# A change to a kernel

A Trainium2 kernel in raw Bass. Each change is traced through the code before it is run; then its result is given, and at the end why.

## The inputs

From the reference program:

~~~python
kernel_name = 'mk_early_fusion_d1_tok_img512_r4_66f2b7'
~~~

The reference program's inputs, by name, type and shape:

~~~text
x: float32 [32, 128, 50, 3]
txt: float32 [32, 128, 128]
L0_tok_W0: float32 [3, 64]
L0_tok_as0: float32 [4, 16]
L0_tok_ad0: float32 [4, 16]
L0_tok_bg0: float32 [64]
L0_tok_R0: float32 [3, 64]
L0_tok_g0: float32 [64]
L0_tok_b0: float32 [64]
L0_tok_W1: float32 [64, 128]
L0_tok_as1: float32 [4, 32]
L0_tok_ad1: float32 [4, 32]
L0_tok_bg1: float32 [128]
L0_tok_R1: float32 [64, 128]
L0_tok_g1: float32 [128]
L0_tok_b1: float32 [128]
L0_tok_W2: float32 [128, 64]
L0_tok_as2: float32 [4, 16]
L0_tok_ad2: float32 [4, 16]
L0_tok_bg2: float32 [64]
L0_tok_R2: float32 [128, 64]
L0_tok_g2: float32 [64]
L0_tok_b2: float32 [64]
L0_tok_fpW: float32 [3200, 128]
L0_tok_fpb: float32 [128]
L0_tok_fng: float32 [128]
L0_tok_fnb: float32 [128]
L0_tok_edge_index: int32 [2, 148]
L0_attn_w_k1: float32 [128, 128]
L0_attn_w_k2: float32 [128, 128]
L0_attn_w_v1: float32 [128, 128]
L0_attn_w_v2: float32 [128, 128]
L0_attn_w_q1: float32 [128, 128]
L0_attn_w_q2: float32 [128, 128]
L0_attn_conv_k_w: float32 [128, 1, 4]
L0_attn_conv_k_b: float32 [128]
L0_attn_conv_v_w: float32 [128, 1, 4]
L0_attn_conv_v_b: float32 [128]
L0_attn_conv_q_w: float32 [128, 1, 4]
L0_attn_conv_q_b: float32 [128]
L0_attn_gate_d_w: float32 [128, 128]
L0_attn_gate_d_b: float32 [128]
L0_attn_gate_lr_w: float32 [128, 128]
L0_attn_gate_lr_b: float32 [128]
L0_attn_gate_m_w: float32 [128, 128]
L0_attn_gate_m_b: float32 [128]
L0_attn_w_out: float32 [128, 128]
L0_attn_mem_w1: float32 [256, 128]
L0_attn_mem_w2: float32 [128, 256]
L0_attn_mom1: float32 [256, 128]
L0_attn_mom2: float32 [128, 256]
L0_ffn_router_w: float32 [8, 128]
L0_ffn_w1: float32 [8, 512, 128]
L0_ffn_b1: float32 [8, 512]
L0_ffn_w2: float32 [8, 128, 512]
L0_ffn_b2: float32 [8, 128]
~~~

## The kernel

This version passes the check below. Parts that the changes do not touch are left out, as marked.

~~~python
import math
import numpy as np
import concourse.bass as bass
from concourse import mybir
from contextlib import ExitStack
G, J, DIN = 4096, 50, 3
HEADS = 4
F0, F1, F2 = 64, 128, 64
P = 128
GH = 2
STEPS = G // (P * GH)
J_EDGES = 2 * (J - 1) + J
CJ = 4
NCH = (J + CJ - 1) // CJ
# ... lines 15 to 18 left out
NG = (NCH + 3) // 4
NT0 = 4 * (NG - 1) + J - CJ * CJ * (NG - 1)
NT = [NT0, GH * NCH, NCH]
T0 = [0, NT0, NT0 + GH * NCH]
TASKS = NT0 + 3 * NCH
AGG = 3 * NCH
PAIRS = [(n + 1) // 2 for n in NT]
P0 = [0, PAIRS[0], PAIRS[0] + PAIRS[1]]
NPAIR = sum(PAIRS)
BATCHES = [(n + 3) // 4 for n in NT]
# ... lines 29 to 32 left out
SQT = TASKS - (NT0 + 1) // 2
SQP = (NT0 + 1) // 2
# ... lines 35 to 51 left out
def build(nc, A, out):
# ... lines 53 to 55 left out
    with ctx:
# ... lines 57 to 128 left out
        S = R[:, 0:NS12].rearrange("p (a j r) -> p a j r", a=GH, r=SW)
# ... lines 130 to 171 left out
            return at.rearrange("p (k a n) -> p k a n", k=3, a=GH)
        def score_rows(l):
            o = y0 + NCH * P if l == 1 else z0 - 3 * NCOL
            return (X2f if l == 1 else X1)[:, o:o + 3 * NCOL].rearrange("p (g n) -> p g n", g=3)
        SQ = sb("SQ", [P, SQN, NCOL])
        EH = J_EDGES // 2
        EN = SQ[0:EH, 1, 0:4]
        HOT_S = SQ[0:EH, 0, 0:2 * J].rearrange("e (t j) -> e t j", t=2)
        HOT_D = SQ[0:EH, 0, 2 * J:2 * J + 2 * JP].rearrange("e (t j) -> e t j", t=2)
        CHAIN = SQ[0:J, 2, 0:J]
        CN = R[:, NS12:NS12 + J * JP // 2].bitcast(bf16).rearrange("p (j i) -> p j i", j=J)
        other = sb("other", [P, 1])
        flag = sb("flag", [P, 1], i32)
        g0 = NS12 + J * JP // 2 + 8
        GM, GD, GW, GR = (R[:, g0 + k * N4:g0 + (k + 1) * N4] for k in range(4))
        GK = SQ[:, 0, 2 * P:2 * P + JP]
        XJ = SQ[:, 1, 0:2 * P].rearrange("p (g n) -> p g n", g=GH)
        HG = SQ[:, 0, 0:2 * P].rearrange("p (g n) -> p g n", g=GH)
        GY = X1[:, 0:GH * J * 12].rearrange("p (g j r) -> p g j r", g=GH, r=12)
        GT4 = X1[:, GH * J * 12:GH * J * 12 + J * 12].rearrange("p (j h d) -> p j h d", h=HEADS, d=DIN)
        NVR = CJ * VR
        VW = TA[:, 1, :]
        VB = TA[:, 0, 0:NVR]
        RV = TB[:, 0:NVR]
        RN = DX[:, 0, 0:NVR]
        RG = DX[:, 1, 0:CJ * RR // 2].bitcast(bf16).rearrange("p (q k n) -> p q k n", q=CJ, k=3)
        RP = TB[0:RR, P:P + NCOL // 2].bitcast(bf16)
        mhalf = sb("mhalf", [P, 1])
        carrier = sb("carrier", [P, 3])
        spare = sb("spare", [P, 3])
        HN = sb("HN", [P, 4, P])
        Ho = sb("Ho", [P, 4, P])
        st = sb("st", [P, 4, 6])
        mv = sb("mv", [P, 4, 2])
        rs, rv, rt = sb("rs", [P, 4]), sb("rv", [P, 4]), sb("rt", [P, 4])
        XT2 = sb("XT2", [P, TOK])
        router = sb("router", [P, 4 * 32])
        LG, PB, top, gtmp = (router[:, k:k + 32].rearrange("p (t e) -> p t e", t=4) for k in range(0, 128, 32))
        mx4 = sb("mx4", [P, 4])
        den4 = sb("den4", [P, 4])
        tix = sb("tix", [P, 4, 8], u32)
        gw = sb("gw", [P, 4, 2])
        gate, tif = LG, PB
        HD = SQ[:, 2:2 + MT, :]
        banks = ctx.enter_context(nc.psum_tensor("bank", [P, 8, NCOL], fp32))
        bank = [banks[:, i, :] for i in range(8)]
        bD, bV = bank[0], bank[5]
        bA = [[bank[1], bank[2]], [bank[6], bank[7]]]
        bZ = [bank[3], bank[4]]
        bZ0 = [bank[6], bank[7], bank[3], bank[4]]
        bR = [banks[:, 1:3, :], banks[:, 6:8, :]]
        def score_copies(l, b):
            if b == 3:
                return [(S[:, :, J - 1:J + 1, :], bank[3][:, 0:4 * SW].rearrange("p (i g r) -> p g i r", i=2, g=GH))]
            o, t = 1 + 16 * b, bank[(6, 7, 4)[b]]
            if l == 1:
                return [(S[:, :, o:o + 16, :],
                         t.rearrange("p (j x) -> p j x", x=32)[:, :, 0:GH * SW].rearrange("p j (g r) -> p g j r", g=GH))]
            t = t.rearrange("p (j g c r) -> p g c j r", j=CJ, g=GH, c=4)
            return [(S[:, gh, o:o + 16, :].rearrange("p (c j) r -> p c j r", j=CJ), t[:, gh, :, :, 0:SW])
                    for gh in range(GH)]
        X1c = X1[:, 0:(NG - 1) * CJ * NCOL].rearrange("p (c x) -> p c x", x=NCOL)
        def out0(n):
            g, j, nc_ = task0(n)
            if nc_ == 1:
                return X1[:, (CJ * (NCH - 1) + j) * P:(CJ * (NCH - 1) + j + 1) * P].unsqueeze(1)
            return X1c[:, CJ * g:CJ * g + CJ, j * P:j * P + P]
        def pair_out(l, m):
            if l == 0:
                g, j, nc_ = task0(2 * m)
                if nc_ == 1:
                    o = (CJ * (NCH - 1) + j) * P
                    return X1[:, o:o + 2 * P]
                return X1c[:, CJ * g:CJ * g + CJ, j * P:j * P + 2 * P]
            if l == 1:
                o = m * NCOL
                return X2[:, :, o:o + joints(m) * P]
            o, e = 2 * m * NCOL, min(2 * (m + 1) * NCOL, J * P)
            return X1[:, o:e]
        def expert_bank(e):
# ... lines 252 to 258 stand in the diff
        c_early = sem("c_early")
        c_loaded = sem("c_loaded")
        raw_ok = sem("raw_ok")
        setup_ps = sem("setup_ps")
        setup_sb = sem("setup_sb")
        seeded = sem("seeded")
        x0_in = sem("x0_in")
        txt_in = sem("txt_in")
        sr_ps = sem("sr_ps")
        sr_sb = sem("sr_sb")
        s_ps = sem("s_ps")
        s_sb = sem("s_sb")
        f_ok = sem("f_ok")
        f0_ok = sem("f0_ok")
        exp_ok = sem("exp_ok")
        parts_ok = sem("parts_ok")
        at_ps = sem("at_ps")
        at_act = sem("at_act")
        dd_ok = sem("dd_ok")
        mu_ok = sem("mu_ok")
        mu_ps = sem("mu_ps")
        mu_sb = sem("mu_sb")
        zt_ok = sem("zt_ok")
        s_ok = sem("s_ok")
        y_pad = sem("y_pad")
        y_ok = sem("y_ok")
        yt_ps = sem("yt_ps")
        yt_sb = sem("yt_sb")
        a_ps = sem("a_ps")
        d_ps = sem("d_ps")
        d_sb = sem("d_sb")
        t_ok = sem("t_ok")
        z_ps = sem("z_ps")
        zs_ok = sem("zs_ok")
        sq_ok = sem("sq_ok")
        v_ps = sem("v_ps")
        vw_sb = sem("vw_sb")
        vt_ps = sem("vt_ps")
        rg_ok = sem("rg_ok")
        rg_ps = sem("rg_ps")
        rp_ok = sem("rp_ok")
        r_ps = sem("r_ps")
        u_ok = sem("u_ok")
        x_ok = sem("x_ok")
        dx_ok = sem("dx_ok")
        fp_ps = sem("fp_ps")
        h_ok = sem("h_ok")
        xt_ps = sem("xt_ps")
        xt_sb = sem("xt_sb")
        q1_ps = sem("q1_ps")
        q1_sb = sem("q1_sb")
        q2_ps = sem("q2_ps")
        q2_sb = sem("q2_sb")
        cv_ok = sem("cv_ok")
        cs_ok = sem("cs_ok")
        ss_ps = sem("ss_ps")
        nr_ok = sem("nr_ok")
        hf_ok = sem("hf_ok")
        sqp_ok = sem("sqp_ok")
        e0_ok = sem("e0_ok")
        q_pad = sem("q_pad")
        q1_th = sem("q1_th")
        qd_th = sem("qd_th")
        qd_ok = sem("qd_ok")
        mh_th = sem("mh_th")
        pool_link = sem("pool_link")
        nb_ps = sem("nb_ps")
        kn_ok = sem("kn_ok")
        mh_ps = sem("mh_ps")
        mh_sb = sem("mh_sb")
        rt_ps = sem("rt_ps")
        rt_sb = sem("rt_sb")
        o_ps = sem("o_ps")
        ho_ok = sem("ho_ok")
        an_ok = sem("an_ok")
        hc_ok = sem("hc_ok")
        lg_ps = sem("lg_ps")
        lgm_ok = sem("lgm_ok")
        rexp_ok = sem("rexp_ok")
        gate_ok = sem("gate_ok")
# ... lines 339 to 341 left out
        hid_ps = sem("hid_ps")
        hid_sb = sem("hid_sb")
        eo_ps = sem("eo_ps")
        acc_ok = sem("acc_ok")
# ... lines 346 to 366 left out
        def _(sp):
            for primed in (g_use, y_ok, ho_ok, eo_ps, d_ps, acc_ok, hid_sb, t_ok, stored):
# ... lines 369 to 412 left out
        def _(pool):
# ... lines 414 to 459 left out
            def squares_0(s):
                for n in range(0, NT0, 2):
# ... lines 462 to 476 left out
            def difference_1(s, c):
                n, o = joints(c) * P, c * NCOL
                pool.wait_ge(d_ps, s * AGG + (GH * (c - 1) + 1 if c >= 2 else 1))
# ... lines 480 to 484 left out
            def take_behind(s, l, n):
                c, gh = task(l, n)
                k, cols, o = T0[l] - NT0 + n, joints(c) * P, c * NCOL
                pool.wait_ge(zt_ok, s * AGG + k + 1)
                dst = X2[:, gh, o:o + cols] if l == 1 else X1[:, o:o + cols]
                TT(dst, dst, TQ[:, k % 3, 0:cols], ALU.subtract).then_inc(zs_ok, 1)
            def layer_1(s):
# ... lines 492 to 496 left out
                for n in range(NT[1]):
# ... lines 498 to 507 left out
            def iteration(s, nxt):
# ... lines 509 to 514 left out
                for n in range(NT[2]):
# ... lines 516 to 544 left out
        def _(pe):
# ... lines 546 to 578 left out
            def neighbours_any(s, l):
                nt = NT[l]
# ... lines 581 to 638 left out
            def variance(s, l, i):
                base = T0[l]
                tasks = range(4 * i, min(4 * i + 4, NT[l]))
# ... lines 642 to 644 left out
                else:
                    pe.wait_ge(sq_ok, s * SQT + NT0 // 2 + base - NT0 + tasks[-1] + 1)
                for n in tasks:
                    q, cols = n % 4, width(l, n)
                    v = V1[:, VR - 1 - i:2 * VR - 1 - i] if l == 1 else V2[:, VR - 2 - 2 * i:2 * VR - 2 - 2 * i]
                    last = mm(bV[32 * q:32 * q + 32, 0:cols], v, SQ[:, n % SQN, 0:cols],
                              start=(i == 0), stop=(n + 4 >= NT[l]), skip_group_check=True)
# ... lines 652 to 673 left out
            def spread_rstd(s, l, m):
                if m >= 2:
                    pe.wait_ge(u_ok, s * NPAIR + P0[l] + m - 1)
                for n in range(2 * m, min(2 * m + 2, NT[l])):
# ... lines 678 to 755 left out
            def product_d(s, l, n):
                c, gh = task(l, n)
                k, cols = T0[l] - NT0 + n, joints(c) * P
                o = c * NCOL
                if k > 0:
                    pe.wait_ge(d_sb, s * AGG + k)
# ... lines 762 to 769 left out
            def spread_alpha(s, l, n):
                c, gh = task(l, n)
                k, cols = T0[l] - NT0 + n, joints(c) * P
                if k >= 2:
                    pe.wait_ge(t_ok, s * AGG + k)
# ... lines 775 to 779 left out
                    else:
                        for g in range(GH):
                            last = mm(b[64 * g:64 * g + 64, 0:cols], sel2[:, c % JS, :],
                                      AT[:, sign, g, o:o + cols], start=True, stop=True)
                last.then_inc(a_ps, 1)
            def own(s, l, n, chain):
                c, gh = task(l, n)
                k, cols = T0[l] + n, joints(c) * P
                o = c * NCOL
                z = bZ[k % 2]
                if chain:
                    if n >= 2:
                        pe.wait_ge(zt_ok, s * AGG + k - NT0 - 1)
                else:
                    pe.wait_ge(zs_ok, s * TASKS + k - 1)
                    if k - NT0 >= 2:
                        pe.wait_ge(sq_ok, s * SQT + NT0 // 2 + k - NT0 - 1)
                if l == 1:
                    mm(z[:, 0:cols], WR1[64 * gh:64 * gh + 64, :], X1[64 * gh:64 * gh + 64, o:o + cols],
                       start=True, stop=False)
                else:
                    for g in range(GH):
                        mm(z[64 * g:64 * g + 64, 0:cols], WR2[:], X2[:, g, o:o + cols], start=True, stop=False,
                           skip_group_check=True)
            def minus_mean(s, l, n):
                c, gh = task(l, n)
                k, cols = T0[l] + n, joints(c) * P
                if n == 0:
                    pe.wait_ge(mu_sb, s * 2 + l)
                for g in range(GH):
                    t = slice(64 * g, 64 * g + MR)
                    if l == 1 and g == gh:
                        last = mm(bZ[k % 2][:, 0:cols], selm[t, c:c + 1].to_broadcast([MR, P]), MB[0][t, 0:cols],
                                  start=False, stop=True)
                    elif l == 2:
                        last = mm(bZ[k % 2][64 * g:64 * g + 64, 0:cols], selm[t, c:c + 1].to_broadcast([MR, F2]),
                                  MB[1][t, 0:cols], start=False, stop=True, skip_group_check=True)
                last.then_inc(z_ps, 1)
            def plus_neighbours(s, l, n):
                c, gh = task(l, n)
                k, cols = T0[l] + n, joints(c) * P
                pe.wait_ge(t_ok, s * AGG + k - NT0 + 2)
                mm(bZ[k % 2][:, 0:cols], (C1 if l == 1 else C2)[:], TA[:, (k - NT0) % 2, 0:cols],
                   start=False, stop=True, skip_group_check=(l == 2)).then_inc(z_ps, 1)
            def graph_layer_any(s, l):
                for n in range(NT[l] + 1):
                    if n < NT[l]:
                        own(s, l, n, False)
                        plus_neighbours(s, l, n)
                    if n > 3 and n % 4 == 0 or n == NT[l]:
                        variance(s, l, (n - 1) // 4)
            def graph_layer(s, l, tail, moe):
                e = 0 if l == 1 else 4
                if l == 1:
                    product_d(s, l, 0)
                alphas_ready(s, l)
                for n in range(NT[l]):
                    if l == 2 and n == 1 and tail:
                        added(s - 1, 3)
                    early = l == 2 and n > 0
                    if early and n + 1 < NT[l]:
                        product_d(s, l, n + 1)
                    spread_alpha(s, l, n)
                    if not early and n + 1 < NT[l]:
                        product_d(s, l, n + 1)
                    if n == 0:
                        mean_rows(s, l)
                        if l == 1 and moe:
                            added(s - 2, 7)
                    own(s, l, n, True)
                    minus_mean(s, l, n)
                    if l == 1 and n == 5 and tail:
                        token_columns(s - 1, bank[5])
                    if l == 1 and n == 7 and tail:
                        token_logits(s - 1)
                    if l == 1 and n == 9 and tail:
                        pe.wait_ge(lgm_ok, s)
                        variance(s, l, 0)
                    elif n % 4 == 3 and n >= 7 and not (n == 7 and l == 1 and tail):
                        variance(s, l, n // 4 - 1)
# ... lines 860 to 871 stand in the diff
                columns_of(Xn, b)
            def token_logits(t):
                pe.wait_ge(xt_sb, t * 2 + 2)
                for q in range(4):
                    last = mm(bank[5][:, 8 * q:8 * q + 8], XT2[:, q * P:q * P + P], rw[:], start=True, stop=True)
                last.then_inc(lg_ps, 1)
# ... lines 878 to 884 stand in the diff
                b = bank[expert_bank(e)]
                for m in units:
                    k = e * MT + m
                    pe.wait_ge(hid_sb, t * E * MT + k + 2)
                    for q in range(4):
                        last = mm(b[:, q * P:q * P + P], HD[:, m, q * P:q * P + P], w2[:, k * P:k * P + P],
                                  start=(m == 0 and q == 0), stop=(m == MT - 1), skip_group_check=True)
                if MT - 1 in units:
                    last.then_inc(eo_ps, 1)
            def added(t, e):
                pe.wait_ge(acc_ok, t * E + e + 2)
            def hidden_done(t, e):
                pe.wait_ge(hid_sb, t * E * MT + e * MT + MT + 1)
            def gate_rows(t):
                pe.wait_ge(gate_ok, t + 1)
                for q in range(4):
                    last = nc.tensor.transpose(bank[5][0:E, q * P:q * P + P], gate[:, q, :], ident)
                last.then_inc(gt_ps, 1)
            def expert_bias(t):
                pe.wait_ge(gt_sb, t + 1)
                for q in range(4):
                    last = mm(bank[5][:, q * P:q * P + P], GT[0:E, q * P:q * P + P], b2, start=True, stop=True)
                last.then_inc(bo_ps, 1)
            def columns_of(xn, b):
                for q in range(4):
                    last = nc.tensor.transpose(b[:, q * P:q * P + P], xn[:, q, :], ident[:])
                last.then_inc(xt_ps, 1)
            def window(w, main, tail, moe):
                t = w - 1
                if main:
                    pe.wait_ge(yt_sb, w * 4 + 4)
                    for n in range(NT0):
                        if n == 2 and tail:
                            pe.wait_ge(hf_ok, t + 1)
                        own_0(w, n)
                        if n in (3, 7):
                            keep_warm(3, bank[0])
                        if n % 4 == 1 and n >= 5:
                            keep_warm(2 if n == 5 else 5, bank[0])
                            variance(w, 0, n // 4 - 1)
                    variance(w, 0, BATCHES[0] - 1)
                    if moe:
                        up(t - 1, 5, (0,))
                    variance_rows(w, 0)
                if tail:
                    pe.wait_ge(h_ok, t + 1)
                    columns_of(Xn, bank[1])
                    pe.wait_ge(xt_sb, t * 2 + 1)
                    mm(bank[2][:], wq1[:], XT[:], start=True, stop=True).then_inc(q1_ps, 1)
                if moe:
                    up(t - 1, 5, (1,) if main else (0, 1))
                if main:
                    if not moe:
                        keep_warm(8, bank[3])
                    rstd_rows(w, 0)
                if tail:
                    pe.wait_ge(q1_sb, t + 1)
                    mm(bank[1][:], wq2[:], Q1, start=True, stop=True).then_inc(q2_ps, 1)
                if moe:
                    up(t - 1, 5, (2, 3))
                    if not main:
                        down(t - 1, 5)
                if main:
                    pe.wait_ge(rp_ok, w * 3 + 1)
                if tail:
                    pe.wait_ge(q2_sb, t + 1)
                for m in range(PAIRS[0] + 2) if main else ():
                    if moe and m == 1:
                        down(t - 1, 5, (0, 1))
                        hidden_done(t - 1, 5)
                    if moe and m == 2:
                        down(t - 1, 5, (2, 3))
                    if moe and m in (3, 4):
                        keep_warm(2, bank[0])
                    if m < PAIRS[0]:
                        spread_rstd(w, 0, m)
                    if m in (3, 5, 7):
                        scores(w, 0, (m - 3) // 2)
                    if m == 5 and tail:
                        key_norms(t)
                if tail:
                    if not main:
                        if moe:
                            up(t - 1, 6, (0, 1))
                        key_norms(t)
                        if moe:
                            up(t - 1, 6, (2, 3))
                    pe.wait_ge(nr_ok, t + 1)
                    for q in range(4):
                        last = mm(bank[0][:, q * P:q * P + P], rs[:, q:q + 1].to_broadcast([P, P]), ident,
                                  start=True, stop=True)
                    last.then_inc(nb_ps, 1)
                if main:
                    score_columns(w, 1)
                if tail:
                    pe.wait_ge(kn_ok, t + 1)
                    if moe:
                        added(t - 1, 5)
                    for m in range(2):
                        mm(bank[5 * m][:], mw1[:, m * P:m * P + P], KN, start=True, stop=True).then_inc(mh_ps, 1)
                if moe and main:
                    up(t - 1, 6)
                    up(t - 1, 7, (0, 1))
                    scores_taken(w, 1)
                    down(t - 1, 6)
                elif moe:
                    down(t - 1, 6, (0, 1))
                if tail:
                    pe.wait_ge(mh_sb, t * 2 + 2)
                    for m in range(2):
                        last = mm(bank[0][:], mw2[:, m * P:m * P + P], MH[:, m, :], start=(m == 0), stop=(m == 1))
                    last.then_inc(rt_ps, 1)
                if moe and main:
                    up(t - 1, 7, (2, 3))
                elif moe:
                    down(t - 1, 6, (2, 3))
                if tail:
                    pe.wait_ge(rt_sb, t + 1)
                    for q in range(4):
                        last = mm(bank[5][:, q * P:q * P + P], RT[:, q * P:q * P + P], wout[:], start=True, stop=True)
                    last.then_inc(o_ps, 1)
                if moe and not main:
                    up(t - 1, 7)
                if moe:
                    down(t - 1, 7, (0, 1))
                if main and tail:
                    if moe:
                        pe.wait_ge(hid_sb, t * E * MT + 1)
                    alpha_parts(w, 1, 0 if moe else 12)
                if moe:
                    down(t - 1, 7, (2, 3))
                if tail and not main:
                    token_columns(t, bank[5])
                    token_logits(t)
            def key_norms(t):
                pe.wait_ge(cs_ok, t + 1)
                for q in range(4):
                    last = mm(bank[0][:, q:q + 1], QS[:, q * P:q * P + P], one[:], start=True, stop=True)
                last.then_inc(ss_ps, 1)
            def experts(t):
                pe.wait_ge(lgm_ok, t + 1)
                for e in range(E):
                    if e == 2:
                        added(t, 1)
# ... lines 1029 to 1038 stand in the diff
                t = s - 1
# ... lines 1040 to 1057 stand in the diff
                        added(t, 0)
                    if m == 9 and tail:
                        hidden_done(t, 1)
                    if m >= 5 and m % 4 in (1, 2):
                        scores(s, 1, m // 4 * 2 - 2 + (m + 3) % 4)
                    if tail and 3 <= m < 7:
                        up(t, 1, (m - 3,))
                    if tail and 7 <= m < 11:
                        down(t, 1, (m - 7,))
                product_d(s, 2, 0)
                if tail:
                    added(t, 1)
                    gate_rows(t)
                score_columns(s, 2)
                if tail:
                    up(t, 2)
                    scores_taken(s, 2)
                    up(t, 3, (0, 1))
                    down(t, 2)
                    expert_bias(t)
                    up(t, 3, (2, 3))
                    pe.wait_ge(f_ok, s * 6 + 4)
                    down(t, 3, (0, 1))
                    hidden_done(t, 3)
                alpha_parts(s, 2, 0 if tail else 30)
                if tail:
                    down(t, 3, (2, 3))
# ... lines 1085 to 1103 stand in the diff
                    if m < PAIRS[2]:
                        spread_rstd(s, 2, m)
                    if tail and m == 5:
                        added(t, 4)
                    if m >= 2:
                        projection(s, m - 2)
                    if m == 5 and nxt:
                        pe.wait_ge(y_ok, s + 3)
                        pose_rows(s + 1, (0, 1))
                    if m == 7 and nxt:
                        pose_rows(s + 1, (2, 3))
                window(s + 1, nxt, True, tail)
            def step_any(s):
                pe.wait_ge(y_ok, s + 2)
                pose_rows(s, range(4))
                window(s, True, False, False)
                for l in (1, 2):
                    if l == 2:
                        score_columns(s, 2)
                    neighbours_any(s, l)
                    graph_layer_any(s, l)
                    variance_rows(s, l)
                    rstd_rows(s, l)
                    pe.wait_ge(rp_ok, s * 3 + l + 1)
                    for m in range(PAIRS[l] + 2):
                        if m < PAIRS[l]:
                            spread_rstd(s, l, m)
                        if m >= 2 and l == 2:
                            projection(s, m - 2)
                        if m >= 5 and l == 1 and m % 4 in (1, 2):
                            scores(s, l, m // 4 * 2 - 2 + (m + 3) % 4)
                window(s + 1, False, True, False)
                experts(s)
                added(s, 7)
            pe.wait_ge(flag_ok, 1)
            graph = pe.value_load(flag[0:1, 0:1])
            with pe.If(graph == 0):
                keep_warm(40, bank[7])
                pe.wait_ge(y_ok, 2)
                pose_rows(0, range(4))
                pe.wait_ge(c_loaded, 16 * NLATE)
                window(0, True, False, False)
                alpha_parts(0, 1, 12)
                iteration(0, False, False, True)
                for s in range(1, STEPS - 1):
                    iteration(s, True, True, True)
                iteration(STEPS - 1, True, True, False)
                experts(STEPS - 1)
            with pe.If(graph != 0):
                pe.wait_ge(c_loaded, 16 * NLATE)
                edge_counts()
                with pe.Fori(0, STEPS) as s:
                    step_any(s)
        @block.scalar
        def _(act):
            A_ = nc.scalar.activation
            act.wait_ge(setup_ps, 1)
            A_(W0bd[:], bank[3][:, 0:P], ACT.Copy)
            A_(sel1[:].rearrange("p j f -> p (j f)"), sel1f[:], ACT.Copy)
            A_(sel2[:].rearrange("p j f -> p (j f)"), sel2f[:], ACT.Copy)
            for part in range(3):
                r = slice(VR * part, VR * part + VR)
                A_(oh[r, :], ident[r, r], ACT.Copy)
            A_(one[:], ones[:, 0:1], ACT.Copy)
            A_(identb[:], ident[:], ACT.Copy).then_inc(setup_sb, 1)
            def softmax_any(s, l):
                for again in range(2):
                    with act.Fori(0, J) as jp:
                        if l == 1 and again:
                            A_(XJ[:, 0, :], X1[:, bass.ds(jp * P, P)], ACT.Copy).then_inc(g_xj, 1)
                        if l == 2 and again:
                            A_(XJ, X2[:, :, bass.ds(jp * P, P)], ACT.Copy).then_inc(g_xj, 1)
                        act.wait_ge(ge_in, ((s * 3 + l) * 2 + again) * J + jp + 1)
                        A_(GW, GW, ACT.Exp).then_inc(ge_out, 1)
                        if l and again:
                            act.wait_ge(g_tp, (s * 2 + (l - 1)) * J + jp + 1)
                            for gh in range(GH):
                                A_(AT[:, 0, gh, :], bank[gh][0:AR, :].bitcast(bf16), ACT.Copy)
                            if l == 1:
                                A_(HG[:, 0, :], bank[6][:, 0:P], ACT.Copy)
# ... lines 1184 to 1201 left out
                act.wait_ge(z_ps, s * TASKS + n + 1)
                z = bZ0[n % 4][:, 0:cols].rearrange("p (c t) -> p c t", t=P)
                A_(out0(n), z, ACT.Copy).then_inc(zs_ok, 1)
                if n % 2:
                    if n >= SQN:
                        act.wait_ge(v_ps, s * NBATCH + (n - SQN) // 4 + 1)
                    A_(SQ[:, n % SQN, 0:cols], bZ0[n % 4][:, 0:cols], ACT.Square).then_inc(sq_ok, 1)
            def variance_out(s, l):
                act.wait_ge(v_ps, s * NBATCH + B0[l] + BATCHES[l])
                A_(VW, bV[:], ACT.Copy).then_inc(vw_sb, 1)
            def rstd_out(s, l):
                act.wait_ge(rg_ps, s * 3 + l + 1)
                A_(RP[:], bank[0][0:RR, 0:NCOL // 2].bitcast(bf16), ACT.Copy).then_inc(rp_ok, 1)
            def gelu(s, l, m):
                act.wait_ge(u_ok, s * NPAIR + P0[l] + m + 1)
                dst = pair_out(l, m)
                A_(dst, dst, ACT.Gelu, bias=v(f"b{l}"), scale=v(f"g{l}")).then_inc(x_ok, 1)
            def score_bank(s, l, b):
                act.wait_ge(sr_ps, s * 6 + 3 * l - 2 + b)
                A_(score_rows(l)[:, b, :], bank[(3, 4, 3)[b]][:], ACT.Copy).then_inc(sr_sb, 1)
            def scores_out(s, l, gates=None):
                score_bank(s, l, 2)
                if gates is not None:
                    gate_out(gates)
                for b in (0, 2):
                    act.wait_ge(s_ps, s * 8 + 4 * l - 3 + b)
                    for dst, src in score_copies(l, b):
                        last = A_(dst, src, ACT.Copy)
                last.then_inc(s_sb, 1)
            def alphas_out(s, l):
                for k in range(4):
                    act.wait_ge(at_ps, s * 8 + 4 * (l - 1) + k + 1)
                    A_(AT[:, k // 2, k % 2, :], alpha_bank(l, k)[0:AR, :].bitcast(bf16), ACT.Copy).then_inc(at_act, 1)
            def mean_columns(s, l):
                act.wait_ge(mu_ps, s * 2 + l)
                for gh in range(GH):
                    t = slice(64 * gh, 64 * gh + MR)
                    last = A_(MB[l - 1][t, :], alpha_bank(l, 3)[t, 0:NCOL // 2].bitcast(bf16), ACT.Copy)
                last.then_inc(mu_sb, 1)
            def take_d(s, l, n):
                c, gh = task(l, n)
                k, cols = T0[l] - NT0 + n, joints(c) * P
                act.wait_ge(d_ps, s * AGG + k + 2)
                if l == 1:
                    if n >= 2:
                        act.wait_ge(t_ok, s * AGG + k)
                    o = P + c % 2 * NCOL
                    last = A_(DR[:, gh, o:o + cols], bD[:, 0:cols], ACT.Copy)
                    if c % 2:
                        last = A_(DR[:, gh, 0:P], bD[:, cols - P:cols], ACT.Copy)
                    last.then_inc(d_sb, 1)
                else:
                    if n >= 3:
                        act.wait_ge(t_ok, s * AGG + k - 1)
                    A_(HS[:, c % 3 * NCOL:c % 3 * NCOL + cols], bD[:, 0:cols], ACT.Copy).then_inc(d_sb, 1)
            def square_any(s, l, n):
                c, gh = task(l, n)
                k, cols = T0[l] + n, joints(c) * P
                act.wait_ge(z_ps, s * TASKS + k + 1)
                if n >= SQN:
                    act.wait_ge(v_ps, s * NBATCH + B0[l] + (n - SQN) // 4 + 1)
                bias = bgc[:, l - 1:l]
                o = c * NCOL
                dst = X2[:, gh, o:o + cols] if l == 1 else X1[:, o:o + cols]
                A_(dst, bZ[k % 2][:, 0:cols], ACT.Identity, bias=bias).then_inc(zs_ok, 1)
                A_(SQ[:, n % SQN, 0:cols], bZ[k % 2][:, 0:cols], ACT.Square, bias=bias).then_inc(sq_ok, 1)
            def square(s, l, n):
                c, gh = task(l, n)
                cols, o = joints(c) * P, c * NCOL
                act.wait_ge(zs_ok, s * TASKS + T0[l] + n + 1)
                if n >= SQN:
                    act.wait_ge(v_ps, s * NBATCH + B0[l] + (n - SQN) // 4 + 1)
                z = X2[:, gh, o:o + cols] if l == 1 else X1[:, o:o + cols]
                A_(SQ[:, n % SQN, 0:cols], z, ACT.Square).then_inc(sq_ok, 1)
            def graph_layer(s, l, tail, moe):
                take_d(s, l, 0)
                for n in range(NT[l] + 3):
                    if n + 1 < NT[l]:
                        take_d(s, l, n + 1)
                    if n == 0:
# ... lines 1282 to 1291 stand in the diff
                        token_weights(s - 1)
                    if l == 1 and n == 13:
                        A_(carrier[:, 2:3], mhalf[:], ACT.Gelu)
            def attention_norm(t, part):
                act.wait_ge(an_ok, t + 1)
                if part == 1:
                    act.wait_ge(hc_ok, t + 1)
                for k in range(4):
                    if part == 0:
                        last = A_(Xn[:, k, :], HN[:, k, :], ACT.Identity, bias=mv[:, k, 0:1], scale=-1.0)
                    else:
                        last = A_(Xn[:, k, :], Xn[:, k, :], ACT.Copy, scale=rs[:, k:k + 1])
                last.then_inc(ho_ok if part else hc_ok, 1)
            def token_columns(t):
                act.wait_ge(xt_ps, t * 2 + 2)
                A_(XT2[:], bank[5][:], ACT.Copy, scale=-1.0).then_inc(xt_sb, 1)
            def token_weights(t):
                act.wait_ge(lgm_ok, t + 1)
                A_(LG[:].rearrange("p t e -> p (t e)"), LG[:].rearrange("p t e -> p (t e)"), ACT.Exp)\
                    .then_inc(rexp_ok, 1)
            def hidden(t, e, units=range(MT)):
                if 0 in units:
                    act.wait_ge(eo_ps, t * E + e + 1)
                if units == (0,) and e in (0, 4):
                    act.wait_ge(v_ps, (t + 1) * NBATCH + B0[2 if e else 1] + BATCHES[2 if e else 1] - 1)
                for m in units:
                    k = e * MT + m
                    act.wait_ge(hid_ps, t * E * MT + k + 1)
                    A_(HD[:, m, :], hidden_bank(e, m), ACT.Gelu, bias=vec[:, FB1 + k:FB1 + k + 1]).then_inc(hid_sb, 1)
            def gate_out(t):
                act.wait_ge(gt_ps, t + 1)
                A_(GT[0:E, :], bank[5][0:E, :], ACT.Copy).then_inc(gt_sb, 1)
            def key_squares(t):
                act.wait_ge(qd_ok, t + 1)
                A_(QS, QD, ACT.Square).then_inc(cs_ok, 1)
            def window(w, main, tail, moe):
                t = w - 1
                for n in range(NT0) if main else ():
                    take_0(w, n)
                if main:
                    variance_out(w, 0)
                    if not tail:
                        A_(carrier[:, 2:3], mhalf[:], ACT.Gelu)
                if tail:
                    act.wait_ge(xt_ps, t * 2 + 1)
                    A_(XT, bank[1][:], ACT.Copy).then_inc(xt_sb, 1)
                    act.wait_ge(q1_ps, t + 1)
                    A_(QD, bank[2][:], ACT.Tanh, scale=0.5).then_inc(q1_th, 1)
                if moe:
                    hidden(t - 1, 5, (0, 1))
                if main:
                    rstd_out(w, 0)
                if tail:
                    act.wait_ge(q2_ps, t + 1)
                    A_(QC[:, :, 3:], bank[1][:].rearrange("p (b t) -> p b t", b=GH), ACT.Copy, scale=0.5)\
                        .then_inc(q2_sb, 1)
                if moe:
                    hidden(t - 1, 5, (2, 3))
                if tail:
                    act.wait_ge(cv_ok, t + 1)
                    A_(QS, QD, ACT.Tanh, scale=0.5).then_inc(qd_th, 1)
                for m in range(PAIRS[0]) if main else ():
                    gelu(w, 0, m)
                    if m == 2 and tail:
                        key_squares(t)
                    if m in (3, 6):
                        score_bank(w, 1, m // 6)
                if tail and not main:
                    key_squares(t)
                if moe and not main:
                    hidden(t - 1, 6)
                if main:
                    scores_out(w, 1)
                if tail:
                    for m in range(2):
                        act.wait_ge(mh_ps, t * 2 + m + 1)
                        A_(MH[:, m, :], bank[5 * m][:], ACT.Tanh, scale=0.5).then_inc(mh_th, 1)
                if moe and main:
                    hidden(t - 1, 6)
                if main and tail:
# ... lines 1372 to 1434 left out
            def step_any(s):
# ... lines 1436 to 1438 left out
                for l in (1, 2):
# ... lines 1440 to 1442 left out
                    for n in range(NT[l]):
# ... lines 1444 to 1473 left out
        def _(dve):
# ... lines 1475 to 1645 left out
            def attend_any(s, l):
# ... lines 1647 to 1713 left out
                nt = NT[l]
# ... lines 1715 to 1761 left out
            def neighbours_any(s, l, n):
                c, gh = task(l, n)
                k, cols = T0[l] - NT0 + n, joints(c) * P
                if k >= 2:
                    dve.wait_ge(z_ps, s * TASKS + NT0 + k - 1)
                o = c * NCOL
                dst = X2[:, gh, o:o + cols] if l == 1 else X1[:, o:o + cols]
                nc.vector.tensor_copy(TA[:, k % 2, 0:cols], dst).then_inc(t_ok, 1)
            def joint_differences(s, n):
                k, cols = T0[2] - NT0 + n, joints(n) * P
                o, h = P + n % 2 * NCOL, n % 3 * NCOL
                dve.wait_ge(t_ok, s * AGG + k + 1)
                dve.wait_ge(d_sb, s * AGG + T0[2] - NT0 + min(n + 2, NCH))
# ... lines 1775 to 1789 left out
            def neighbours(s, l, n):
                c, gh = task(l, n)
                k, cols = T0[l] - NT0 + n, joints(c) * P
# ... lines 1793 to 1796 left out
                else:
                    ring = DR[:, gh, :]
                    dve.wait_ge(d_sb, s * AGG + k + 1)
                    if c == 0:
                        link(nc.vector.memset(ring[:, 0:P], 0.0))
                dve.wait_ge(a_ps, s * AGG + k + 1)
                if k >= 3:
                    dve.wait_ge(zs_ok, s * TASKS + NT0 + k - 2)
                if s or k:
                    dve.wait_ge(zt_ok, s * AGG + k)
                behind = ring[:, c % 2 * NCOL:c % 2 * NCOL + cols]
                both = bass.AP(behind.tensor, behind.offset, [behind.ap[0], [P, 2], [1, cols]])
                TT(TQ[:, k % 3:4:3 - k % 3, 0:cols], bR[k % 2][:, :, 0:cols], both, ALU.mult).then_inc(t_ok, 1)
                if l == 2 and n + 1 < NT[l]:
                    joint_differences(s, n + 1)
                dve.wait_ge(t_ok, s * AGG + k + 2)
                dve.wait_ge(z_ps, s * TASKS + NT0 + k + 1)
                o = c * NCOL
                dst = X2[:, gh, o:o + cols] if l == 1 else X1[:, o:o + cols]
                STT(dst, bZ[(NT0 + k) % 2][:, 0:cols], bgc[:, l - 1:l], TQ[:, 3, 0:cols], ALU.add, ALU.add)\
                    .then_inc(zt_ok, 1)
            def rstd(s, l):
# ... lines 1819 to 1827 left out
                dve.wait_ge(zs_ok, s * TASKS + T0[l] + NT[l])
# ... lines 1829 to 2010 left out
            def iteration(s, moe, nxt):
                t = s - 1
                for n in range(NT[1]):
# ... lines 2014 to 2040 left out
                for n in range(NT[2]):
# ... lines 2042 to 2061 left out
            def step_any(s):
# ... lines 2063 to 2065 left out
                for l in (1, 2):
# ... lines 2067 to 2069 left out
                    for n in range(NT[l]):
# ... lines 2071 to 2193 left out
~~~

## The check

Each version is built for the chip and then run in the instruction-level simulator with its race detector on. The run must end, and the outputs must be finite and agree with the reference within bounds. A version can fail by a data race, a semaphore race, a deadlock, NaN or inf, wrong values, a read of memory that it has not written, or a refusal by the build. The simulator fills memory that was never written with NaN and refuses most reads of bytes that still belong to an earlier tile.

## Change 1, to the kernel above

~~~diff
--- before.py
+++ after.py
@@ -252,7 +252,7 @@
             return (5, 5, 6, 7, 5, 5, 4, 3)[e]
         def hidden_bank(e, m):
             if e in (0, 4):
-                return bank[(0, 2, 1, 2)[m]]
+                return bank[((0, 2, 1, 6) if e == 0 else (0, 6, 7, 1))[m]]
             return bank[{1: (0, 4), 3: (3, 4), 5: (6, 7)}.get(e, (1, 2))[m % 2]]
         def alpha_bank(l, k):
             return bank[(1, 2, 6, 7)[k] if l == 1 else (1, 2, 3, 4)[k]]
@@ -860,12 +860,18 @@
                 if tail:
                     pe.wait_ge(d_sb, s * AGG + T0[l] - NT0 + NT[l])
                     up(s - 1, e, (0,))
+                    if l == 2:
+                        pe.wait_ge(t_ok, s * AGG + T0[l] - NT0 + NT[l])
+                        up(s - 1, e, (1, 2))
                 variance(s, l, BATCHES[l] - 2)
-                if tail:
-                    pe.wait_ge(t_ok, s * AGG + T0[l] - NT0 + NT[l] + 1)
+                if tail and l == 1:
+                    pe.wait_ge(t_ok, s * AGG + T0[l] - NT0 + NT[l])
                     up(s - 1, e, (1,))
                 variance(s, l, BATCHES[l] - 1)
                 if tail:
+                    if l == 1:
+                        up(s - 1, e, (2,))
+                    pe.wait_ge(t_ok, s * AGG + T0[l] - NT0 + NT[l] + 1)
                     pe.wait_ge(hid_sb, (s - 1) * E * MT + e * MT + 2)
             def token_columns(t, b):
                 pe.wait_ge(ho_ok, t + 2)
@@ -878,7 +884,7 @@
             def up(t, e, units=range(MT)):
                 for m in units:
                     k = e * MT + m
-                    if m >= 2 or e == 7:
+                    if m >= 2 and e not in (0, 4) or e == 7:
                         pe.wait_ge(hid_sb, t * E * MT + k)
                     mm(hidden_bank(e, m), w1[:, k * P:k * P + P], XT2[:], start=True, stop=True).then_inc(hid_ps, 1)
             def down(t, e, units=range(MT)):
@@ -1029,10 +1035,13 @@
                         gate_rows(t)
                     if e == 1:
                         added(t, 0)
-                    up(t, e)
+                    up(t, e, (0, 1))
+                    if e == 4:
+                        added(t, e - 1)
+                    up(t, e, (2, 3))
                     if e == 2:
                         expert_bias(t)
-                    if e > 1:
+                    if e > 1 and e != 4:
                         added(t, e - 1)
                     down(t, e)
             def iteration(s, tail, moe, nxt):
@@ -1040,18 +1049,15 @@
                 graph_layer(s, 1, tail, moe)
                 variance_rows(s, 1)
                 if tail:
-                    up(t, 0, (2, 3))
-                    down(t, 0, (0,))
+                    up(t, 0, (3,))
+                    down(t, 0, (0, 1, 2))
                 else:
                     keep_warm(18, bank[3])
                 rstd_rows(s, 1)
                 if tail:
-                    down(t, 0, (1, 2))
-                    hidden_done(t, 0)
+                    down(t, 0, (3,))
                 pe.wait_ge(rp_ok, s * 3 + 2)
                 for m in range(PAIRS[1] + 2):
-                    if m == 2 and tail:
-                        down(t, 0, (3,))
                     if m < PAIRS[1]:
                         spread_rstd(s, 1, m)
                     if tail and m == 3:
@@ -1085,19 +1091,16 @@
                 graph_layer(s, 2, tail, moe)
                 variance_rows(s, 2)
                 if tail:
-                    up(t, 4, (2, 3))
-                    down(t, 4, (0, 1))
+                    up(t, 4, (3,))
+                    down(t, 4, (0, 1, 2))
                 else:
                     keep_warm(18, bank[3])
                 rstd_rows(s, 2)
                 if tail:
-                    down(t, 4, (2,))
-                    hidden_done(t, 4)
+                    down(t, 4, (3,))
                 pe.wait_ge(rp_ok, s * 3 + 3)
                 for m in range(PAIRS[2] + 2):
                     if m == 2:
-                        if tail:
-                            down(t, 4, (3,))
                         keep_warm(2, bank[4])
                     if m == 3:
                         keep_warm(1, bank[0])
@@ -1282,10 +1285,10 @@
                         mean_columns(s, l)
                     if l == 1 and n in (1, 2) and tail:
                         attention_norm(s - 1, n - 1)
+                    if n >= 3:
+                        square(s, l, n - 3)
                     if n == NT[l] + 2 and moe:
                         hidden(s - 1, 0 if l == 1 else 4, (0,))
-                    if n >= 3:
-                        square(s, l, n - 3)
                     if l == 1 and n == 6 and tail:
                         token_columns(s - 1)
                     if l == 1 and n == 11 and tail:
~~~

### Trace

1. The hunks, in order.
   - `hidden_bank`: e=0 units go from banks 0,2,1,2 to 0,2,1,6; e=4 units go to 0,6,7,1.
   - PE `graph_layer` tail: e=4 issues units 1,2 before `variance(BATCHES-2)`. e=0 issues unit 1 at a `t_ok` count one lower and unit 2 after the last variance. The full `t_ok` wait moves to the end.
   - `up`: the `hid_sb` wait goes for e=0 and e=4.
   - `experts`: `up` is split in two, and `added(3)` moves earlier for e=4.
   - PE `iteration`, e=0 and e=4: only unit 3 is left for after `variance_rows`. Downs 0 to 2 come before `rstd_rows` and down 3 after it; `hidden_done` is removed.
   - ACT `graph_layer`: the `hidden` unit 0 call moves behind the last `square`.

2. Constants. NCH=13, NG=4, NT0=14, NT=[14,26,13], AGG=39, BATCHES=[4,7,4]. Four units per expert give MT=4. The primed list includes `t_ok`, `hid_sb`, `eo_ps`, `acc_ok` and `d_ps`. One priming count agrees with `dve.wait_ge(t_ok, s * AGG + k + 2)` right after task k's own increment, so k done means k+2.

3. Layer 1, e=0. Does the lower `t_ok` count free bank 2? The wait is s*39+26, so k=24 is done. `bR[k % 2]` gives even k banks 1,2 and odd k banks 6,7. Tasks 24 and 25 are the last, so banks 1 and 2 have had their last read. Unit 1 in bank 2 and unit 2 in bank 1 follow that wait on the PE queue. Unit 3 goes to bank 6 only after the wait for s*39+27, which means k=25 is done. Unit 0 in bank 0 still waits for `d_sb` at s*39+26, the last copy of `bD`. All four are covered.

4. Layer 2, e=4. The first wait is s*39+26+13 = s*39+39, so k=37 is done. k=37 is odd and the last user of banks 6,7; k=38 uses 1,2. Units 1,2 in banks 6,7 are therefore free of `TT` reads. Could an expert sum still be there? `expert_bank` puts e=2 in 6 and e=3 in 7; `added(s - 1, 3)` at n=1 waits for both additions. Unit 3 in bank 1 comes after the wait for s*39+40, k=38. `alpha_bank(2, k)` holds banks 1 to 4 and never 6 or 7.

5. Is the dropped `hid_sb` wait in `up` needed? It guarded bank reuse inside one expert, as unit 3 over unit 1 in bank 2. Each unit now has its own bank: {0,2,1,6} and {0,6,7,1}. No reuse remains inside e=0 or e=4.

6. Do `variance_rows` and `rstd_rows` write a bank that now holds undrained units? Their bodies are left out. Before, bank 2 was held across `variance_rows`; now 2,1 or 6,7 are. `rstd_out` reads bank 0, and unit 0 is drained by `hid_sb` at e*4+2, kept at the tail's end. In `window`, expert 5's unit 0 in bank 6 is already issued before `variance_rows(w, 0)`, and unit 1 in bank 7 before `rstd_rows(w, 0)`. The printed lines show no use of bank 1 there by either function.

7. Removed `hidden_done(t, 0)`: its count is t*32+5. `down(t, 0, (3,))` waits for t*32+k+2 with k=3, also t*32+5, and stands before the `spread_rstd` loop. For e=4 both are t*32+21. All hidden banks are drained before `spread_rstd`, as before.

8. Bank 5 for the downs. `down(t, 0, ...)` already began after `variance_rows` and still does, with `start` on m=0, q=0. Adding units 1 and 2 changes no first access to `bV`.

9. ACT order. Can `hidden` unit 0 after the last `square` make a cycle? It waits for `v_ps` through batch BATCHES-2. Layer 1: batch 5 needs square 23, issued at n=26; the move happens at n=28, behind square 25. Layer 2: batch 2 needs square 11, issued at n=14; the move is at n=15, behind square 12. PE issues unit 0 and that variance before waiting for the last square. In layer 2 PE also waits for `t_ok` of k=37 first, which hangs on DVE and on spreads already issued. `eo_ps` needs the previous expert's down, earlier on PE. No cycle arises.

10. Does unit 0 overwrite a live square? HD unit 0 is SQ slot 2. SQN is at least 6 and its line is left out. With 6, the last tasks 24,25 and 12 use slots 0,1 and 0, and batch 5's slots 2 to 5 are covered by the `v_ps` wait. The same wait had to protect slot 2 from the last batch's reads before the move.

11. Downs before `rstd_rows`: PE now needs units 1,2 from ACT before it issues `rstd_rows`. If ACT ran `rstd_out` before `hidden` unit 2, the two would block each other. The deciding ACT `iteration` lines are left out. Formerly, up of unit 3 needed unit 1 drained before `rstd_rows`, and all four ups stood before it while `hidden_done` stood before the `rp_ok` wait. That fits gelus placed ahead of `rstd_out`, and no printed line shows the opposite order.

12. `experts`: e=0 takes banks 0,2,1,6, where expert 5's unit 2 in 6 and expert 7's units in 1,2 were drained by their downs. e=4 unit 1 in bank 6 follows `added(2)` from e=3; units 2,3 in 7,1 follow the new `added(t, 3)`. That addition needs only down(3), already issued. Expert 5 in banks 6,7 comes after `down(t, 4)`, which waits for all e=4 units. In `step_any`, the `h_ok` wait in `window` precedes the bank 6 write.

13. Each new write is a matmul into one PSUM bank, 512 columns, legal for TensorE. The Trainium skill's PSUM page makes two engines in one bank and quadrant at once a collision, and these matmuls write all 128 partitions, so the guards here go by bank; steps 3, 4 and 12 give a wait for each one.

14. Weighing. The riskiest new access is e=4's units in banks 6,7 ahead of task 38's completion, closed by `t_ok` s*39+39 with the even/odd bank split. The left-out ACT order in step 11 is the remaining doubt. The forecast is that the version passes.

Verdict before the run: it passes the check (chance of passing: 80 in 100).

### Result

The version passed the check. It also gave the right result on a Trainium2 chip.

## Why change 1 passed

A near version failed with a data race:

~~~text
PsumBankConflict: PSUM bank conflict (core 0): DVE READ(bank) and the earlier PE WRITE(bank) both use PSUM bank 7, partitions 0-31, and nothing orders them: the earlier instruction is PE instruction #14685 and engine DVE is only synchronized with PE instructions through #14682.
Prior Instruction I-22890 :  PE Matmult out=[dt.float32@bank_set+3584:[[4096, 128], [1, 512]]] in=[dt.float32@XT2_set:[[512, 128], [1, 512]], dt.float32@c_w1_set+2304:[[4096, 128], [1, 128]]] start_tensor_calc=True stop_tensor_calc=True tile_size=(128, 128) tile_position=(0, 0)  update:S[hid_ps]++1
[cut]
~~~

From that version to this one:

~~~diff
--- before.py
+++ after.py
@@ -1036,8 +1036,11 @@
                     if e == 1:
                         added(t, 0)
-                    up(t, e)
+                    up(t, e, (0, 1))
+                    if e == 4:
+                        added(t, e - 1)
+                    up(t, e, (2, 3))
                     if e == 2:
                         expert_bias(t)
-                    if e > 1:
+                    if e > 1 and e != 4:
                         added(t, e - 1)
                     down(t, e)
~~~

The easiest place to break is `experts`, the path that runs the experts without the layer's tail. There e=3 sums into bank 7, since `expert_bank` returns `(5, 5, 6, 7, 5, 5, 4, 3)[e]`, and the new `hidden_bank` puts e=4's unit 2 in bank 7 as well, from `(0, 6, 7, 1)`. DVE must have read e=3's sum before PE overwrites that bank.

In the near version `up(t, e)` issued all four units and `added(t, e - 1)` came only after them. Its message names PE `Matmult` with `update:S[hid_ps]++1` as the earlier access and a DVE READ as the later one, both in bank 7 with nothing ordering them. The operands `XT2_set` and `c_w1_set` mark an `up` matmul. The column offset 2304 is 18*128, so k=18, which is e=4, m=2. The DVE reader is likely the addition of e=3's sum; the message does not print it.

This version issues `up(t, e, (0, 1))`, then `if e == 4: added(t, e - 1)`, then units 2 and 3. The `acc_ok` wait now stands before the bank 7 write. In the interleaved path, `added(s - 1, 3)` in layer 2 does the same work. The deciding rule is the message's: two engines in one PSUM bank and the same quadrant of 32 partitions must be ordered; the Trainium skill's PSUM page agrees.

The trace in hindsight. The forecast was right, and step 12 decided it: the new `added(t, 3)` before units 2 and 3 is what the near version lacks. Step 4 covers the same bank in the tail path.

False: step 10's last sentence. The `v_ps` wait in `hidden` runs only through batch BATCHES-2, as step 9 says, so it never protected slot 2 from the last batch's reads; with SQN at 6 that batch reads only slots 0 and 1 and leaves slot 2 alone. Step 2's constants, the `t_ok` counts and the `hid_sb` counts t*32+5 and t*32+21 hold on recount.

Steps 6 and 11 rested on left-out lines, the bodies of `variance_rows` and `rstd_rows` and ACT's `iteration`; step 10 rested on an unseen `SQN`. The pass settles these for the simulator: no conflict and no deadlock appeared. The correct run on the chip is one observation beside it.

To carry over. When scratch tiles move to other PSUM banks, list every path that issues them, and in each find the wait that proves the previous holder of that bank was read, placed before the first new write.
